# A change to a kernel

A Trainium2 kernel in raw Bass. Each change is traced through the code before it is run; then its result is given, and at the end why.

## The inputs

From the reference program:

~~~python
kernel_name = 'mk_dlrm_tower_d1_rec_r8_b3b5a1'
~~~

The reference program's inputs, by name, type and shape:

~~~text
dense_ctx: float32 [2048, 16]
ids: int32 [2048, 32]
tbl_0: float32 [1250, 16]
tbl_1: float32 [1250, 16]
tbl_2: float32 [1000, 16]
tbl_3: float32 [1000, 16]
tbl_4: float32 [125000, 16]
tbl_5: float32 [1000, 16]
tbl_6: float32 [12500, 16]
tbl_7: float32 [12500, 16]
tbl_8: float32 [12500, 16]
tbl_9: float32 [12500, 16]
tbl_10: float32 [1250, 16]
tbl_11: float32 [12500, 16]
tbl_12: float32 [12500, 16]
tbl_13: float32 [125000, 16]
tbl_14: float32 [125000, 16]
tbl_15: float32 [125000, 16]
tbl_16: float32 [1000, 16]
tbl_17: float32 [125000, 16]
tbl_18: float32 [125000, 16]
tbl_19: float32 [125000, 16]
tbl_20: float32 [125000, 16]
tbl_21: float32 [125000, 16]
tbl_22: float32 [12500, 16]
tbl_23: float32 [125000, 16]
tbl_24: float32 [12500, 16]
tbl_25: float32 [12500, 16]
tbl_26: float32 [1000, 16]
tbl_27: float32 [1000, 16]
tbl_28: float32 [1250, 16]
tbl_29: float32 [12500, 16]
tbl_30: float32 [1250, 16]
tbl_31: float32 [125000, 16]
W_top1: float32 [512, 512]
b_top1: float32 [512]
W_top2: float32 [512, 256]
b_top2: float32 [256]
W_top3: float32 [256, 1]
~~~

## The kernel

This version passes the check below. Lines that stand in the diff are not repeated here, as marked.

~~~python
from collections import namedtuple
from contextlib import ExitStack
import concourse.bass as bass
from concourse import mybir
P = 128
TILES = 2
SLOTS = 2 * TILES
PRODS = 2
ROUND = float(3 * 2 ** 22)
F32 = mybir.dt.float32
BF16 = mybir.dt.bfloat16
F16 = mybir.dt.float16
I32 = mybir.dt.int32
ALU = mybir.AluOpType
ACT = mybir.ActivationFunctionType
# ... lines 16 to 27 stand in the diff
    return signals * (turn + 1 + buffers)
def dlrm_tower(nc, kinds, dense, ids, ids_by_half, looked_tables, gathered_tables, consts, w1, b1, w2, b2, w3,
               identity, out):
    B, F = ids.shape
    D = gathered_tables[0].shape[1]
    TERMS = D // 2
    KINDS = len(kinds)
    LOOKED = sum(k.fields for k in kinds)
    GATHERED = F - LOOKED
    N1, N2 = w1.shape[1], w2.shape[1]
    ND = dense.shape[1]
    HALF = P * TILES
# ... lines 40 to 49 stand in the diff
        def psum(name, shape):
            return ctx.enter_context(nc.psum_tensor(name, shape, F32))
        def sem(name):
            return ctx.enter_context(nc.semaphore(name))
        def sems(name, n):
            return [sem(f"{name}{i}") for i in range(n)]
        idx = sb("idx", [P, SLOTS, GATHERED], I32)
        idx_looked = sb("idx_looked", [P, B // P, LOOKED], I32)
        emb = sb("emb", [P, SLOTS, F * D])
        dense_sb = sb("dense_sb", [P, B // P, ND])
        prod = sb("prod", [P, PRODS, D, PAIRS + ND])
        zT = sb("zT", [P, K1, HALF])
        h1 = sb("h1", [P, K2, HALF])
        h2 = sb("h2", [P, K3, HALF])
        y = sb("y", [1, B])
        w1_sb = sb("w1_sb", [P, K1, N1])
        w2_sb = sb("w2_sb", [P, K2, N2])
        w3_sb = sb("w3_sb", [P, K3])
        b1_sb = sb("b1_sb", [P, K2])
        b2_sb = sb("b2_sb", [P, K3])
        ident = sb("ident", [P, P])
        const = sb("const", [P, consts.shape[1]])
        rows_in = sb("rows_in", [HALVES * LOOKED, HALF], I32)
        scaled_rows = sb("scaled_rows", [HALVES * LOOKED, HALF])
# ... lines 74 to 80 stand in the diff
        picked = [sb(f"picked_{k.name}", [P, k.fields * k.inner, D]) for k in kinds]
        block_of = sb("block_of", [P, B // P, LOOKED])
        within = sb("within", [P, B // P, LOOKED])
        prod_flat = prod[:, :, :, :].rearrange("p b d q -> p (b d q)")
        raw, at = [], 0
        for k in kinds:
            size = k.fields * k.outer * k.inner * D
            raw.append(prod_flat[0:k.rows, at:at + size].rearrange("p (a c) -> p a c", c=k.inner * D))
            at += size
        tables = []
        for n, k in enumerate(kinds):
            lot = k.fields if k.outer * k.inner < P // 2 else 1
            tables += [(n, slice(f * k.outer, (f + lot) * k.outer)) for f in range(0, k.fields, lot)]
        zT_ps = [psum(f"zT_ps{i}", [P, K1, P]) for i in range(2)]
        mlp_ps = [psum(f"mlp_ps{i}", [P, 512]) for i in range(2)]
        y_ps = psum("y_ps", [1, HALF])
        rows_ps = [psum(f"rows_ps_{k.name}", [P, k.fields * k.inner * D]) for k in kinds]
        weights_loaded = sem("weights_loaded")
        const_loaded = sem("const_loaded")
        ids_loaded = sem("ids_loaded")
        tables_loaded = sems("tables_loaded", len(tables))
        high_made = sem("high_made")
        rest_made = sem("rest_made")
        middle_made = sem("middle_made")
        low_made = sem("low_made")
        blocks_found = sem("blocks_found")
        within_found = sem("within_found")
        masks_made = sem("masks_made")
        rows_in_loaded = sem("rows_in_loaded")
        rows_scaled = sem("rows_scaled")
        numbers_made = sem("numbers_made")
# ... lines 112 to 125 stand in the diff
        zT_copied = sem("zT_copied")
        h1_made = sem("h1_made")
        h1_relu = sem("h1_relu")
        h2_made = sem("h2_made")
        h2_relu = sem("h2_relu")
        y_made = sem("y_made")
# ... lines 132 to 137 stand in the diff
                sp.dma_start(idx[:, s, :], ids[bass.ds(row, P), LOOKED:]).then_inc(idx_loaded[s], 16)
            load_idx(0, 0)
            sp.dma_start(rows_in[:, :], ids_by_half).then_inc(rows_in_loaded, 16)
            sp.dma_start(const[:, :], consts).then_inc(const_loaded, 16)
            sp.dma_start(idx_looked[:, :, :], ids.rearrange("(t p) f -> p t f", p=P)[:, :, 0:LOOKED]
# ... lines 143 to 231 stand in the diff
                nc.scalar.copy(parts[n][0:kinds[n].rows, field, 1, :], raw[n][:, field, :]).then_inc(middle_made, 1)
# ... lines 233 to 247 stand in the diff
            middle(len(tables) - 1)
            act.wait_ge(weights_loaded, 16 * 6)
            with act.Fori(0, GROUPS - 1) as g:
# ... lines 251 to 258 stand in the diff
                for k in kinds:
                    f = slice(k.first, k.first + k.fields)
                    nc.vector.tensor_scalar(within[:, :, f], idx_looked[:, :, f], -(k.inner - 1) / 2, 1.0 / k.inner,
                                            ALU.add, ALU.mult).then_inc(blocks_found, 1)
                dve.wait_ge(blocks_found, KINDS)
                nc.vector.tensor_scalar(block_of[:, :, :], within[:, :, :], ROUND, ROUND,
                                        ALU.add, ALU.subtract).then_inc(blocks_found, 1)
                dve.wait_ge(blocks_found, KINDS + 1)
                for k in kinds:
                    f = slice(k.first, k.first + k.fields)
                    nc.vector.scalar_tensor_tensor(within[:, :, f], block_of[:, :, f], -float(k.inner),
                                                   idx_looked[:, :, f], ALU.mult, ALU.add).then_inc(within_found, 1)
                dve.wait_ge(within_found, KINDS)
                for n, k in enumerate(kinds):
                    shape = [P, B // P, k.fields, k.inner]
                    nc.vector.tensor_tensor(
                        mask[n][:, :, :, :],
                        within[:, :, k.first:k.first + k.fields].unsqueeze(3).to_broadcast(shape),
                        const[:, IOTA:IOTA + k.inner].unsqueeze(1).unsqueeze(1).to_broadcast(shape),
                        ALU.is_equal).then_inc(masks_made, 1)
            def number_blocks():
                c = const[0:HALVES * LOOKED, :]
                nc.vector.tensor_scalar(scaled_rows[:, :], rows_in[:, :], c[:, 1:2], c[:, 2:3],
                                        ALU.mult, ALU.add).then_inc(rows_scaled, 1)
                dve.wait_ge(rows_scaled, 1)
                nc.vector.tensor_scalar(numbers[:, :], scaled_rows[:, :], ROUND, ROUND,
                                        ALU.add, ALU.subtract).then_inc(numbers_made, 1)
            def split_tables():
                for i in range(len(tables) + 1):
                    if i < len(tables):
                        n, lot = tables[i]
                        dve.wait_ge(high_made, i + 1)
                        nc.vector.tensor_tensor(raw[n][:, lot, :], raw[n][:, lot, :],
                                                parts[n][0:kinds[n].rows, lot, 0, :],
                                                ALU.subtract).then_inc(rest_made, 1)
                    if i:
                        n, lot = tables[i - 1]
                        dve.wait_ge(middle_made, i)
# ... lines 297 to 310 stand in the diff
                    dve.wait_ge(looked_up[n], done(tile, 1, SLOTS))
                    dve.wait_ge(selected, KINDS * tile + n + 1)
                    at_tile = mask[n][:, bass.ds(tile, 1), :, :].rearrange("p t f a -> p (t f a)")
                    nc.vector.tensor_tensor(
# ... lines 315 to 357 stand in the diff
            number_blocks()
            dve.wait_ge(ids_loaded, 16)
            make_masks()
            split_tables()
# ... lines 362 to 373 stand in the diff
                if s + 1 < SLOTS:
                    select(GROUPS - 1, s + 1)
        @block.tensor
        def _(pe):
            def look_up(g, s):
# ... lines 379 to 388 stand in the diff
                            for part in range(3):
                                last = nc.tensor.matmul(
                                    rows_ps[n][:, f * k.inner * D:(f + 1) * k.inner * D],
                                    hot[n][0:k.rows, s // TILES, a, f, cols],
                                    parts[n][0:k.rows, f * k.outer + a, part, :],
                                    start=(a == 0 and part == 0), stop=(a == k.outer - 1 and part == 2))
# ... lines 395 to 430 stand in the diff
                                  *((n, SLOTS) for n in looked_up)):
                pe.sem_inc(signal, count)
            pe.wait_ge(low_made, len(tables))
            look_up(0, 0)
            look_up(0, 1)
            pe.wait_ge(weights_loaded, 16 * 6)
            with pe.Fori(0, GROUPS - 1) as g:
                for s in range(SLOTS):
# ... lines 439 to 451 stand in the diff
    for rows, most, outer in LOOK_UP:
        fields = [f for f, n in enumerate(row_counts) if n == rows][:most]
        partitions = next(p for p in range(P, 0, -1) if rows % (p * outer) == 0)
        kinds.append(Kind(str(rows), len(fields), len(order), partitions, outer, rows // (partitions * outer),
                          column))
        column += outer
        order += fields
    return kinds, order + [f for f in range(len(row_counts)) if f not in order]
def kernel(**inputs):
    import numpy as np
    import concourse.bacc as bacc
    from concourse.bass_utils import run_bass_kernel_spmd
    nc = bacc.Bacc("TRN2", target_bir_lowering=False, num_devices=1)
    arrays = {}
    def dram(name, a):
        a = np.ascontiguousarray(a)
        arrays[name] = a
        return nc.dram_tensor(name, a.shape, mybir.dt.from_np(a.dtype), kind="ExternalInput").ap()
    B, F = inputs["ids"].shape
    kinds, order = plan([inputs[f"tbl_{f}"].shape[0] for f in range(F)])
    looked = sum(k.fields for k in kinds)
    partition = np.arange(P)
    scale, shift = np.zeros(P), np.zeros(P)
    for k in kinds:
        fields = (partition % looked >= k.first) & (partition % looked < k.first + k.fields)
        scale[fields] = 1 / k.inner
        shift[fields] = -(k.inner - 1) / (2 * k.inner)
    columns = [np.ones(P), scale, shift]
    for k in kinds:
# ... lines 481 to 492 stand in the diff
    rows += range(pairs, w1.shape[0])
    def by_partition(v):
# ... lines 495 to 502 stand in the diff
               looked_tables, gathered_tables, dram("consts", consts), dram("w1", w1[rows]),
               dram("b1", by_partition(inputs["b_top1"])), dram("w2", inputs["W_top2"]),
               dram("b2", by_partition(inputs["b_top2"])), dram("w3", by_partition(inputs["W_top3"])),
               dram("identity", np.eye(P, dtype=np.float32)), out)
    return run_bass_kernel_spmd(nc, [arrays], core_ids=[0]).results[0]["out"]
~~~

## The check

Each version is built for the chip and then run in the instruction-level simulator with its race detector on. The run must end, and the outputs must be finite and agree with the reference within bounds. A version can fail by a data race, a semaphore race, a deadlock, NaN or inf, wrong values, a read of memory that it has not written, or a refusal by the build. The simulator fills memory that was never written with NaN and refuses most reads of bytes that still belong to an earlier tile.

## Change 1, to the kernel above

~~~diff
--- before.py
+++ after.py
@@ -16,12 +16,30 @@
 AX_X = mybir.AxisListType.X
 Kind = namedtuple("Kind", "name fields first rows outer inner number")
 def pair_blocks(fields):
-    blocks, at, half = [], 0, fields // 2
-    while half:
-        blocks.append((half, at))
-        at += (fields // (2 * half)) * half * half
-        half //= 2
-    return blocks, at
+    portions, column = [], 0
+    def add(lower, upper, repeats, width, height):
+        nonlocal column
+        portions[-1].append((lower, upper, repeats, width, height, column))
+        column += repeats * width * height
+    half, quarter = fields // 2, fields // 4
+    for first, size in ((0, half), (half, quarter), (half + quarter, quarter)):
+        portions.append([])
+        if first:
+            add(0, first, 1, half, size)
+        if first > half:
+            add(half, first, 1, quarter, size)
+        width = size // 2
+        while width:
+            repeats = size // (2 * width)
+            if repeats < width:
+                for k in range(repeats):
+                    at = first + 2 * width * k
+                    add(at, at + width, 1, width, width)
+            else:
+                for j in range(width):
+                    add(first, first + width + j, repeats, width, 1)
+            width //= 2
+    return portions, column
 def free(turn, signals=1):
     return signals * (turn + 1)
 def done(turn, signals=1, buffers=1):
@@ -40,10 +58,11 @@
     HALVES = B // HALF
     GROUPS = B // (P * SLOTS)
     K1, K2, K3 = w1.shape[0] // P, N1 // P, N2 // P
-    blocks, PAIRS = pair_blocks(F)
-    STEPS = sum(k.outer for k in kinds)
+    portions, PAIRS = pair_blocks(F)
+    ENDS = (F // 2, F // 2 + F // 4, F)
+    COLUMNS = [blocks[0][-1] for blocks in portions] + [PAIRS]
     IOTA = consts.shape[1] - max(k.inner for k in kinds)
-    assert PAIRS + ND == w1.shape[0] and STEPS % 2 == 0
+    assert PAIRS + ND == w1.shape[0] and kinds[-1].outer % 2 == 0
     with ExitStack() as ctx:
         def sb(name, shape, dt=F32):
             return ctx.enter_context(nc.sbuf_tensor(name, shape, dt))
@@ -74,7 +93,7 @@
         numbers = sb("numbers", [HALVES * LOOKED, HALF], F16)
         numbers_dram = nc.dram_tensor("numbers_dram", (HALVES * LOOKED, HALF), F16, kind="Internal").ap()
         wide = sb("wide", [P, 2, LOOKED, HALF], F16)
-        dist = sb("dist", [P, 2, max(k.fields for k in kinds), HALF], BF16)
+        dist = sb("dist", [P, 2, kinds[-1].fields, HALF], BF16)
         hot = [sb(f"hot_{k.name}", [P, 2, k.outer, k.fields, HALF], BF16) for k in kinds]
         parts = [sb(f"parts_{k.name}", [P, k.fields * k.outer, 3, k.inner * D], BF16) for k in kinds]
         mask = [sb(f"mask_{k.name}", [P, B // P, k.fields, k.inner]) for k in kinds]
@@ -112,14 +131,14 @@
         numbers_stored = sem("numbers_stored")
         wide_loaded = sems("wide_loaded", 2)
         dist_made = sem("dist_made")
-        hot_made = sem("hot_made")
+        hot_made = sems("hot_made", KINDS)
         looked_up = sems("looked_up", KINDS)
         masked = sems("masked", KINDS)
         selected = sem("selected")
         idx_loaded = sems("idx_loaded", SLOTS)
         dense_loaded = sem("dense_loaded")
         gather_begun = sem("gather_begun")
-        gathered = sems("gathered", SLOTS)
+        gathered = [sems(f"gathered{s}_", 3) for s in range(SLOTS)]
         multiplied = sems("multiplied", SLOTS)
         halved = sem("halved")
         summed = sem("summed")
@@ -132,6 +151,11 @@
         y_copied = sem("y_copied")
         y_stored = sem("y_stored")
         block = ctx.enter_context(nc.Block())
+        def load_wide(queue, q, half):
+            numbers_by_half = numbers_dram.rearrange("(h f) n -> h (f n)", f=LOOKED)
+            queue.dma_start(wide[:, q, :, :].rearrange("p f n -> p (f n)"),
+                            numbers_by_half[bass.ds(half, 1), :].to_broadcast([P, LOOKED * HALF])
+                            ).then_inc(wide_loaded[q], 16)
         @block.sync
         def _(sp):
             def load_idx(s, row):
@@ -143,89 +167,82 @@
                          ).then_inc(ids_loaded, 16)
             for i, (n, lot) in enumerate(tables):
                 k = kinds[n]
-                for f in range(lot.start // k.outer, lot.stop // k.outer):
-                    table = looked_tables[n][f].rearrange("(p a c) d -> p a (c d)", p=k.rows, a=k.outer)
-                    for p in (slice(0, k.rows // 16 * 16), slice(k.rows // 16 * 16, k.rows)):
-                        sp.dma_start(raw[n][p, f * k.outer:(f + 1) * k.outer, :], table[p, :, :]
-                                     ).then_inc(tables_loaded[i], 16)
+                for p in (slice(0, k.rows // 16 * 16), slice(k.rows // 16 * 16, k.rows)):
+                    sp.dma_start(raw[n][p, lot, :], looked_tables[n][p, lot, :]).then_inc(tables_loaded[i], 16)
             for s in range(1, SLOTS):
                 load_idx(s, s * P)
             sp.dma_start(dense_sb[:, :, :], dense.rearrange("(t p) n -> p t n", p=P)).then_inc(dense_loaded, 16)
             with sp.Fori(1, GROUPS) as g:
                 for s in range(SLOTS):
-                    sp.wait_ge(gathered[s], 16 * GATHERED * g)
+                    for n, begin in enumerate((LOOKED, *ENDS[:-1])):
+                        sp.wait_ge(gathered[s][n], 16 * (ENDS[n] - begin) * g)
                     load_idx(s, (g * SLOTS + s) * P)
+                    if s % TILES == 0:
+                        q = s // TILES
+                        for n, k in enumerate(kinds):
+                            sp.wait_ge(hot_made[n], k.outer * (2 * g + q - 1) + 2)
+                        load_wide(sp, q, 2 * g + q)
         @block.gpsimd
         def _(pool):
             with pool.Fori(0, GROUPS) as g:
                 for s in range(SLOTS):
-                    pool.wait_ge(multiplied[s], free(g))
+                    pool.wait_ge(multiplied[s], free(g, 2))
                     pool.wait_ge(idx_loaded[s], 16 * (g + 1))
                     pool.sem_inc(gather_begun, 1)
                     for i in range(GATHERED):
                         f = LOOKED + i
+                        portion = sum(f >= end for end in ENDS)
                         nc.gpsimd.indirect_dma_start(
                             emb[:, s, f * D:(f + 1) * D], None, gathered_tables[i],
-                            bass.IndirectOffsetOnAxis(ap=idx[:, s, i:i + 1], axis=0)).then_inc(gathered[s], 16)
+                            bass.IndirectOffsetOnAxis(ap=idx[:, s, i:i + 1], axis=0)).then_inc(gathered[s][portion], 16)
         @block.scalar
         def _(act):
-            def load_wide(q, half):
-                numbers_by_half = numbers_dram.rearrange("(h f) n -> h (f n)", f=LOOKED)
-                act.dma_start(wide[:, q, :, :].rearrange("p f n -> p (f n)"),
-                              numbers_by_half[bass.ds(half, 1), :].to_broadcast([P, LOOKED * HALF])
-                              ).then_inc(wide_loaded[q], 16)
-            def one_hot(g, q, n, begin, end):
-                k, half = kinds[n], 2 * g + q
-                step = sum(j.outer for j in kinds[:n])
+            def one_hot(g, q):
+                n, half = KINDS - 1, 2 * g + q
+                k = kinds[n]
                 def distance(a):
-                    act.wait_ge(hot_made, STEPS * half + free(step + a))
-                    nc.scalar.activation(dist[0:k.rows, (step + a) % 2, 0:k.fields, :],
+                    act.wait_ge(hot_made[n], free(k.outer * half + a))
+                    nc.scalar.activation(dist[0:k.rows, a % 2, :, :],
                                          wide[0:k.rows, q, k.first:k.first + k.fields, :], ACT.Abs,
                                          bias=const[0:k.rows, k.number + a:k.number + a + 1]).then_inc(dist_made, 1)
                 act.wait_ge(wide_loaded[q], 16 * (g + 1))
                 act.wait_ge(looked_up[n], free(half, TILES))
-                distance(begin)
-                for a in range(begin, end):
-                    if a + 1 < end:
+                distance(0)
+                for a in range(k.outer):
+                    if a + 1 < k.outer:
                         distance(a + 1)
-                    act.wait_ge(dist_made, STEPS * (half - 2) + step + a + 1)
-                    nc.scalar.activation(hot[n][0:k.rows, q, a, :, :], dist[0:k.rows, (step + a) % 2, 0:k.fields, :],
-                                         ACT.Relu, bias=const[0:k.rows, 0:1], scale=-1.0).then_inc(hot_made, 1)
+                    act.wait_ge(dist_made, k.outer * (half - 2) + a + 1)
+                    nc.scalar.activation(hot[n][0:k.rows, q, a, :, :], dist[0:k.rows, a % 2, :, :],
+                                         ACT.Relu, bias=const[0:k.rows, 0:1], scale=-1.0).then_inc(hot_made[n], 1)
+            def copy_sums(tile, s):
+                act.wait_ge(summed, done(tile, 1, PRODS))
+                nc.scalar.copy(zT[:, :, (s % TILES) * P:(s % TILES + 1) * P], zT_ps[s % 2][:, :, :]
+                               ).then_inc(zT_copied, 1)
+            def layers(turn, sample, cols):
+                width = cols.stop - cols.start
+                act.wait_ge(h2_made, free(turn, K3))
+                for m in range(K2):
+                    act.wait_ge(h1_made, free(turn, K2) + m + 1)
+                    nc.scalar.activation(h1[:, m, cols], mlp_ps[m % 2][:, cols], ACT.Relu,
+                                         bias=b1_sb[:, m:m + 1]).then_inc(h1_relu, 1)
+                act.wait_ge(y_made, free(turn))
+                for m in range(K3):
+                    act.wait_ge(h2_made, free(turn, K3) + m + 1)
+                    nc.scalar.activation(h2[:, m, cols], mlp_ps[m % 2][:, cols], ACT.Relu,
+                                         bias=b2_sb[:, m:m + 1]).then_inc(h2_relu, 1)
+                act.wait_ge(y_made, done(turn))
+                nc.scalar.copy(y[:, bass.ds(sample, width)], y_ps[0:1, cols]).then_inc(y_copied, 1)
+                act.wait_ge(y_copied, done(turn))
+                act.dma_start(out[bass.ds(sample, width), :].rearrange("b o -> o b"),
+                              y[:, bass.ds(sample, width)]).then_inc(y_stored, 16)
             def half_work(g, q, ahead):
                 half = 2 * g + q
-                last = KINDS - 1
-                outer = kinds[last].outer
+                act.wait_ge(h1_made, free(half, K2))
+                copy_sums(TILES * half, 0)
                 if ahead:
-                    act.wait_ge(hot_made, done(STEPS * (half + 1) - 1, 1, 2))
-                    load_wide(q, half + 2)
-                act.wait_ge(h1_made, free(half, K2))
-                for i in range(TILES):
-                    s = q * TILES + i
-                    act.wait_ge(summed, done(g * SLOTS + s, 1, PRODS))
-                    nc.scalar.copy(zT[:, :, i * P:(i + 1) * P], zT_ps[s % 2][:, :, :]).then_inc(zT_copied, 1)
-                    if ahead and i == 0:
-                        for n in range(last):
-                            one_hot(g + 1, q, n, 0, kinds[n].outer)
-                        one_hot(g + 1, q, last, 0, outer // 2)
-                act.wait_ge(h2_made, free(half, K3))
-                for m in range(K2):
-                    act.wait_ge(h1_made, free(half, K2) + m + 1)
-                    nc.scalar.activation(h1[:, m, :], mlp_ps[m % 2][:, 0:HALF], ACT.Relu,
-                                         bias=b1_sb[:, m:m + 1]).then_inc(h1_relu, 1)
-                act.wait_ge(y_made, free(half))
-                for m in range(K3):
-                    act.wait_ge(h2_made, free(half, K3) + m + 1)
-                    nc.scalar.activation(h2[:, m, :], mlp_ps[m % 2][:, 0:HALF], ACT.Relu,
-                                         bias=b2_sb[:, m:m + 1]).then_inc(h2_relu, 1)
-                act.wait_ge(y_made, done(half))
-                nc.scalar.copy(y[:, bass.ds(half * HALF, HALF)], y_ps[0:1, :]).then_inc(y_copied, 1)
-                act.wait_ge(y_copied, done(half))
-                act.dma_start(out[bass.ds(half * HALF, HALF), :].rearrange("b o -> o b"),
-                              y[:, bass.ds(half * HALF, HALF)]).then_inc(y_stored, 16)
-                if ahead:
-                    one_hot(g + 1, q, last, outer // 2, outer)
-            for signal, count in ((hot_made, 2), (zT_copied, 2), (h1_relu, K2), (h2_relu, K3), (y_copied, 1)):
-                act.sem_inc(signal, count)
+                    one_hot(g + 1, q)
+                copy_sums(TILES * half + 1, 1)
+                layers(half, half * HALF, slice(0, HALF))
             def middle(i):
                 n, field = tables[i]
                 act.wait_ge(rest_made, i + 1)
@@ -233,15 +250,15 @@
             act.wait_ge(numbers_made, 1)
             act.dma_start(numbers_dram, numbers[:, :]).then_inc(numbers_stored, 16)
             act.wait_ge(numbers_stored, 16)
-            load_wide(0, 0)
-            load_wide(1, 1)
+            load_wide(act, 0, 0)
+            load_wide(act, 1, 1)
             for tensor, source in ((ident[:, :], identity), (b1_sb[:, :], b1), (b2_sb[:, :], b2), (w3_sb[:, :], w3),
                                    (w1_sb[:, :, :], w1.rearrange("(c p) n -> p c n", p=P)),
                                    (w2_sb[:, :, :], w2.rearrange("(c p) n -> p c n", p=P))):
                 act.dma_start(tensor, source).then_inc(weights_loaded, 16)
             for i, (n, field) in enumerate(tables):
                 k = kinds[n]
-                act.wait_ge(tables_loaded[i], 32 * (field.stop - field.start) // k.outer)
+                act.wait_ge(tables_loaded[i], 32)
                 nc.scalar.copy(parts[n][0:k.rows, field, 0, :], raw[n][:, field, :]).then_inc(high_made, 1)
                 if i:
                     middle(i - 1)
@@ -251,8 +268,11 @@
                 half_work(g, 0, True)
                 half_work(g, 1, True)
             half_work(GROUPS - 1, 0, False)
-            half_work(GROUPS - 1, 1, False)
-            act.wait_ge(y_stored, 16 * 2 * GROUPS)
+            act.wait_ge(h1_made, free(HALVES - 1, K2))
+            for i in range(TILES):
+                copy_sums(TILES * (HALVES - 1) + i, i)
+                layers(HALVES - 1 + i, (HALVES - 1) * HALF + i * P, slice(i * P, (i + 1) * P))
+            act.wait_ge(y_stored, 16 * (HALVES - 1 + TILES))
         @block.vector
         def _(dve):
             def make_masks():
@@ -297,14 +317,15 @@
                         nc.vector.tensor_tensor(parts[n][0:kinds[n].rows, lot, 2, :], raw[n][:, lot, :],
                                                 parts[n][0:kinds[n].rows, lot, 1, :],
                                                 ALU.subtract).then_inc(low_made, 1)
-            def one_hot(half):
-                dve.wait_ge(wide_loaded[half], 16)
-                for n, k in enumerate(kinds):
+            def one_hot(g, q, some):
+                dve.wait_ge(wide_loaded[q], 16 * (g + 1))
+                for n, k in enumerate(some):
+                    dve.wait_ge(looked_up[n], free(2 * g + q, TILES))
                     for a in range(k.outer):
-                        nc.vector.tensor_scalar(hot[n][0:k.rows, half, a, :, :],
-                                                wide[0:k.rows, half, k.first:k.first + k.fields, :],
+                        nc.vector.tensor_scalar(hot[n][0:k.rows, q, a, :, :],
+                                                wide[0:k.rows, q, k.first:k.first + k.fields, :],
                                                 const[0:k.rows, k.number + a:k.number + a + 1], 0.0,
-                                                ALU.add, ALU.is_equal).then_inc(hot_made, 1)
+                                                ALU.add, ALU.is_equal).then_inc(hot_made[n], 1)
             def select(g, s):
                 tile = g * SLOTS + s
                 for n, k in enumerate(kinds):
@@ -315,43 +336,52 @@
                         picked[n][:, :, :], rows_ps[n][:, :].rearrange("p (a d) -> p a d", d=D),
                         at_tile.unsqueeze(2).to_broadcast([P, k.fields * k.inner, D]),
                         ALU.mult).then_inc(masked[n], 1)
-                dve.wait_ge(multiplied[s], free(g))
+                dve.wait_ge(multiplied[s], free(g, 2))
                 for n, k in enumerate(kinds):
                     dve.wait_ge(masked[n], done(tile))
                     nc.vector.reduce_sum(
                         emb[:, s, k.first * D:(k.first + k.fields) * D].rearrange("p (f d) -> p f d", d=D),
                         picked[n][:, :, :].rearrange("p (f a) d -> p f d a", a=k.inner),
                         AX_X).then_inc(selected, 1)
-            def multiply(s, half, at):
-                n = F // (2 * half)
-                e = emb[:, s, :].rearrange("p (b u j d) -> p b u j d", b=n, u=2, j=half)
-                o = prod[:, s % PRODS, :, at:at + n * half * half].rearrange(
-                    "p d (b j i) -> p b j i d", b=n, j=half, i=half)
-                if n < half:
-                    for b in range(n):
-                        low = e[:, b, 0, :, :].unsqueeze(1).to_broadcast([P, half, half, D])
-                        high = e[:, b, 1, :, :].unsqueeze(2).to_broadcast([P, half, half, D])
-                        last = nc.vector.tensor_tensor(o[:, b, :, :, :], low, high, ALU.mult)
+            def multiply(s, lower, upper, repeats, width, height, column):
+                o = prod[:, s % PRODS, :, column:column + repeats * width * height]
+                if repeats == 1:
+                    shape = [P, height, width, D]
+                    low = fields_of(s, lower, width).unsqueeze(1).to_broadcast(shape)
+                    high = fields_of(s, upper, height).unsqueeze(2).to_broadcast(shape)
+                    o = o.rearrange("p d (j i) -> p j i d", j=height)
                 else:
-                    for j in range(half):
-                        high = e[:, :, 1, j, :].unsqueeze(2).to_broadcast([P, n, half, D])
-                        last = nc.vector.tensor_tensor(o[:, :, j, :, :], e[:, :, 0, :, :], high, ALU.mult)
-                return last
+                    span = 2 * width * repeats
+                    first = lower // span * span
+                    low = fields_of(s, first, span).rearrange("p (r i) d -> p r i d", r=repeats)[:, :, 0:width, :]
+                    j = upper - first
+                    high = fields_of(s, first, span).rearrange("p (r i) d -> p r i d", r=repeats)[:, :, j:j + 1, :]
+                    high = high.to_broadcast([P, repeats, width, D])
+                    o = o.rearrange("p d (r i) -> p r i d", r=repeats)
+                return nc.vector.tensor_tensor(o, low, high, ALU.mult)
+            def fields_of(s, first, count):
+                return emb[:, s, first * D:(first + count) * D].rearrange("p (f d) -> p f d", d=D)
+            def halve(s, begin, end):
+                terms = prod[:, s % PRODS, :, begin:end]
+                nc.vector.tensor_tensor(terms[:, 0:TERMS, :], terms[:, 0:TERMS, :], terms[:, TERMS:, :],
+                                        ALU.add).then_inc(halved, 1)
             def pairs(g, s):
                 tile = g * SLOTS + s
                 dve.wait_ge(summed, free(tile))
                 at_tile = dense_sb[:, bass.ds(tile, 1), :].rearrange("p t n -> p (t n)")
                 nc.vector.tensor_copy(prod[:, s % PRODS, 0, PAIRS:], at_tile)
                 dve.wait_ge(selected, done(tile, KINDS))
-                dve.wait_ge(gathered[s], 16 * GATHERED * (g + 1))
-                for half, at in blocks:
-                    last = multiply(s, half, at)
-                last.then_inc(multiplied[s], 1)
-                dve.wait_ge(multiplied[s], done(g))
-                terms = prod[:, s % PRODS, :, 0:PAIRS]
-                nc.vector.tensor_tensor(terms[:, 0:TERMS, :], terms[:, 0:TERMS, :], terms[:, TERMS:, :],
-                                        ALU.add).then_inc(halved, 1)
-            for signal, count in ((selected, KINDS), *((m, 1) for m in (*masked, *multiplied))):
+                begin = LOOKED
+                for n, blocks in enumerate(portions):
+                    dve.wait_ge(gathered[s][n], 16 * (ENDS[n] - begin) * (g + 1))
+                    begin = ENDS[n]
+                    for b in blocks:
+                        last = multiply(s, *b)
+                    if n:
+                        last.then_inc(multiplied[s], 1)
+                        dve.wait_ge(multiplied[s], free(g, 2) + n)
+                        halve(s, COLUMNS[n] if n > 1 else 0, COLUMNS[n + 1])
+            for signal, count in ((selected, KINDS), *((h, 2) for h in hot_made), *((m, 1) for m in masked), *((m, 2) for m in multiplied)):
                 dve.sem_inc(signal, count)
             dve.wait_ge(const_loaded, 16)
             dve.wait_ge(rows_in_loaded, 16)
@@ -362,12 +392,14 @@
             dve.wait_ge(dense_loaded, 16)
             dve.wait_ge(masks_made, KINDS)
             dve.wait_ge(low_made, len(tables))
-            one_hot(0)
+            one_hot(0, 0, kinds)
             select(0, 0)
-            one_hot(1)
+            one_hot(0, 1, kinds)
             with dve.Fori(0, GROUPS - 1) as g:
                 for s in range(SLOTS):
                     pairs(g, s)
+                    if s % TILES == 0:
+                        one_hot(g + 1, s // TILES, kinds[:-1])
                     select(g + (s + 1) // SLOTS, (s + 1) % SLOTS)
             for s in range(SLOTS):
                 pairs(GROUPS - 1, s)
@@ -379,10 +411,8 @@
                 tile = g * SLOTS + s
                 half = 2 * g + s // TILES
                 cols = slice((s % TILES) * P, (s % TILES + 1) * P)
-                steps = 0
                 for n, k in enumerate(kinds):
-                    steps += k.outer
-                    pe.wait_ge(hot_made, 2 + STEPS * half + steps)
+                    pe.wait_ge(hot_made[n], k.outer * (half + 1) + 2)
                     pe.wait_ge(masked[n], free(tile))
                     for f in range(k.fields):
                         for a in range(k.outer):
@@ -395,36 +425,36 @@
                     last.then_inc(looked_up[n], 1)
             def sum_pairs(g, s):
                 tile = g * SLOTS + s
-                pe.wait_ge(halved, tile + 1)
                 pe.wait_ge(zT_copied, free(tile))
                 for c in range(K1):
+                    pe.wait_ge(halved, 2 * tile + (1 if (c + 1) * P <= COLUMNS[2] else 2))
                     for d in range(TERMS):
                         n = P if d == 0 else min(P, PAIRS - c * P)
                         last = nc.tensor.matmul(
                             zT_ps[s % 2][0:n, c, :], prod[:, s % PRODS, d, c * P:c * P + n], ident[:, :],
                             start=(d == 0), stop=(d == TERMS - 1), is_transpose=True)
                 last.then_inc(summed, 1)
-            def layers(half):
-                pe.wait_ge(zT_copied, done(TILES * half + TILES - 1, 1, 2))
+            def layers(turn, last_tile, cols):
+                pe.wait_ge(zT_copied, done(last_tile, 1, 2))
                 for m in range(K2):
                     if m >= 2:
-                        pe.wait_ge(h1_relu, free(half, K2) + m - 1)
+                        pe.wait_ge(h1_relu, free(turn, K2) + m - 1)
                     else:
-                        pe.wait_ge(h2_relu, free(half, K3))
+                        pe.wait_ge(h2_relu, free(turn, K3))
                     for c in range(K1):
-                        last = nc.tensor.matmul(mlp_ps[m % 2][:, 0:HALF], w1_sb[:, c, m * P:(m + 1) * P], zT[:, c, :],
-                                                start=(c == 0), stop=(c == K1 - 1))
+                        last = nc.tensor.matmul(mlp_ps[m % 2][:, cols], w1_sb[:, c, m * P:(m + 1) * P],
+                                                zT[:, c, cols], start=(c == 0), stop=(c == K1 - 1))
                     last.then_inc(h1_made, 1)
                 for m in range(K3):
-                    pe.wait_ge(h1_relu, done(half, K2))
+                    pe.wait_ge(h1_relu, done(turn, K2))
                     for c in range(K2):
-                        last = nc.tensor.matmul(mlp_ps[m % 2][:, 0:HALF], w2_sb[:, c, m * P:(m + 1) * P], h1[:, c, :],
-                                                start=(c == 0), stop=(c == K2 - 1))
+                        last = nc.tensor.matmul(mlp_ps[m % 2][:, cols], w2_sb[:, c, m * P:(m + 1) * P],
+                                                h1[:, c, cols], start=(c == 0), stop=(c == K2 - 1))
                     last.then_inc(h2_made, 1)
-                pe.wait_ge(h2_relu, done(half, K3))
-                pe.wait_ge(y_copied, free(half))
+                pe.wait_ge(h2_relu, done(turn, K3))
+                pe.wait_ge(y_copied, free(turn))
                 for c in range(K3):
-                    last = nc.tensor.matmul(y_ps[0:1, :], w3_sb[:, c:c + 1], h2[:, c, :],
+                    last = nc.tensor.matmul(y_ps[0:1, cols], w3_sb[:, c:c + 1], h2[:, c, cols],
                                             start=(c == 0), stop=(c == K3 - 1))
                 last.then_inc(y_made, 1)
             for signal, count in ((summed, PRODS), (h1_made, K2), (h2_made, K3), (y_made, 1),
@@ -439,13 +469,16 @@
                     sum_pairs(g, s)
                     look_up(g + (s + 2) // SLOTS, (s + 2) % SLOTS)
                     if s % TILES == TILES - 1:
-                        layers(2 * g + s // TILES)
+                        layers(2 * g + s // TILES, g * SLOTS + s, slice(0, HALF))
             for s in range(SLOTS):
                 sum_pairs(GROUPS - 1, s)
                 if s + 2 < SLOTS:
                     look_up(GROUPS - 1, s + 2)
-                if s % TILES == TILES - 1:
-                    layers(2 * (GROUPS - 1) + s // TILES)
+                if s == TILES - 1:
+                    layers(HALVES - 2, TILES * (HALVES - 1) - 1, slice(0, HALF))
+                if s >= TILES:
+                    layers(HALVES - 1 + s - TILES, SLOTS * (GROUPS - 1) + s,
+                           slice((s - TILES) * P, (s - TILES + 1) * P))
 LOOK_UP = ((1000, 32, 2), (1250, 32, 2), (12500, 2, 10))
 def plan(row_counts):
     kinds, order, column = [], [], 3
@@ -481,12 +514,12 @@
         columns += [-(partition * k.outer + a) for a in range(k.outer)]
     columns += [np.full(P, b) for b in range(max(k.inner for k in kinds))]
     consts = np.stack(columns, axis=1).astype(np.float32)
-    blocks, pairs = pair_blocks(F)
+    portions, pairs = pair_blocks(F)
     rows = []
-    for half, _ in blocks:
-        for lower in range(0, F, 2 * half):
-            for b in range(lower + half, lower + 2 * half):
-                for a in range(lower, lower + half):
+    for lower, upper, repeats, width, height, _ in (b for blocks in portions for b in blocks):
+        for at in range(0, 2 * width * repeats, 2 * width):
+            for b in range(upper + at, upper + at + height):
+                for a in range(lower + at, lower + at + width):
                     i, j = sorted((order[a], order[b]))
                     rows.append(i * F - i * (i + 1) // 2 + j - i - 1)
     w1 = np.asarray(inputs["W_top1"])
@@ -495,8 +528,11 @@
         return np.asarray(v).reshape(-1, P).T
     ids = np.asarray(inputs["ids"])[:, order]
     ids_by_half = ids[:, :looked].reshape(-1, P * TILES, looked).transpose(0, 2, 1).reshape(-1, P * TILES)
-    looked_tables = [[dram(f"table_{f}", inputs[f"tbl_{f}"]) for f in order[k.first:k.first + k.fields]]
-                     for k in kinds]
+    looked_tables = [
+        dram(f"tables_{k.name}", np.concatenate(
+            [np.asarray(inputs[f"tbl_{f}"]).reshape(k.rows, k.outer, -1) for f in order[k.first:k.first + k.fields]],
+            axis=1))
+        for k in kinds]
     gathered_tables = [dram(f"table_{f}", inputs[f"tbl_{f}"]) for f in order[looked:]]
     out = nc.dram_tensor("out", (B, 1), F32, kind="ExternalOutput").ap()
     dlrm_tower(nc, kinds, dram("dense", inputs["dense_ctx"]), dram("ids", ids), dram("ids_by_half", ids_by_half),
~~~

### Trace

**Step 1. Hunks in order.**
- `pair_blocks` now returns three portions of six-field blocks and a column total.
- `COLUMNS` and `ENDS` are new. `STEPS` goes. The parity assert is on `kinds[-1].outer`.
- `dist` shrinks to the last kind's fields.
- `hot_made` becomes one semaphore per kind. `gathered` becomes three per slot.
- `load_wide` moves to block scope and takes a queue.
- SP: table loads come two per lot. Gather waits go per portion. `wide` is reloaded for later halves.
- Pool: `multiplied` is waited as `free(g, 2)`, and the increment goes to `gathered[s][portion]`.
- ACT: `one_hot` does only the last kind. `copy_sums` and `layers` are split out. The loop of `act.sem_inc(signal, count)` is removed.
- ACT prologue and tail: `tables_loaded` waits 32, and the last half runs per tile.
- DVE: `one_hot(g, q, some)`, `multiply`, `fields_of`, `halve` and `pairs` change, and so does the credit loop.
- PE: `look_up`, `sum_pairs` and `layers` waits change, with a split tail.
- Host: the order of `w1` rows and the concatenated tables.

**Step 2. Table loads.** The host array per kind is `[rows, fields*outer, inner*D]`, from `reshape(k.rows, k.outer, -1)` joined on axis 1. The load `raw[n][p, lot, :]` from `looked_tables[n][p, lot, :]` matches in shape, and a row index (p·outer + a)·inner + c agrees with the old rearrange. With 1000 rows and outer 2, `partitions` is 125, so the slices are 0:112 and 112:125. Two DMAs at 16 give 32, and ACT waits 32. The counts agree.

**Step 3. `hot_made[n]` with two incrementing engines.** Take the last kind, outer 10. DVE credits 2, then makes 10 for half 0 (12) and 10 for half 1 (22). PE waits `k.outer * (half + 1) + 2`: 12, then 22. Could ACT's first increments for half 2 satisfy PE's wait for 22? `distance(0)` waits `free(20)` = 21 and `distance(1)` waits 22, and both precede the first Relu. So every DVE increment lands before ACT's first. No ambiguity follows.

`dist` slot `a % 2` is rewritten only after the count reaches 10·half + a + 1, which with credit 2 means the Relu two steps back has finished. `dist_made` waits 10·(half−2) + a + 1, which is ACT's own count.

**Step 4. `wide` reload on SP.** At g = 1, q = 0 the wait is outer·1 + 2 for every kind: half 0 of each one-hot is complete, so readers of `wide[:, 0]` have finished. ACT then waits `wide_loaded[0]` ≥ 32 at its call `one_hot(1, 0)`, as does DVE. The first contents came through `numbers_stored` before `load_wide(act, ...)`. This is ordered.

**Step 5. `hot` overwrite.** DVE and ACT wait `looked_up[n]` ≥ `free(half, TILES)` = 2(half+1). The credit is `SLOTS` = 4 from PE. Half 2 needs 6, so two look-ups are done, both of half 0. Halves 0 and 1 need 2 and 4, met by PE's credit.

**Step 6. `multiplied` and `halve`.** Credit is 2, and two increments come per turn (n = 1, 2). The wait `free(g, 2) + n` at g = 0 is 3, then 4. Pool waits 2, then 4 at g = 1. The counts agree. `halve` covers columns 0 to `COLUMNS[2]` at n = 1, then the rest at n = 2, so `halved` rises by 2 per tile. PE waits `2 * tile + 1` for a chunk ending within `COLUMNS[2]`, else `2 * tile + 2`. `halved` has no credit and needs none.

**Step 7. Removed credits on ACT.** The old block had `for signal, count in ((hot_made, 2), (zT_copied, 2), (h1_relu, K2), (h2_relu, K3), (y_copied, 1)):` with `act.sem_inc(signal, count)`. The waits that depend on them:
- `zT_copied`: PE `pe.wait_ge(zT_copied, free(tile))`, and `done(last_tile, 1, 2)` in `layers`.
- `h1_relu`: `free(turn, K2) + m - 1` and `done(turn, K2)`.
- `h2_relu`: `free(turn, K3)` and `done(turn, K3)`.
- `y_copied`: PE `free(turn)`, ACT `done(turn)`.

All of these still count the credit: `done` adds a buffer term, and `free(0)` is 1 rather than 0.

Are the credits issued elsewhere? The new DVE loop lists `selected`, `hot_made`, `masked` and `multiplied`. PE's loop lists `summed`, `h1_made`, `h2_made`, `y_made` and `looked_up`. Pool's and SP's printed bodies have no such increment for these four. The ACT block is wholly printed: old lines 143 to 231 in one hunk, 232 in the kernel text, 233 to 247 in the next hunk, then 248 to 258. No added line there credits `zT_copied`, `h1_relu`, `h2_relu` or `y_copied`. Only `hot_made` moved, to DVE.

**Step 8. The first trip.** PE: credits, `low_made`, `look_up(0, 0)`, `look_up(0, 1)`, `weights_loaded`, then `sum_pairs(0, 0)`. Its first instruction is `pe.wait_ge(zT_copied, free(tile))`, which is 1 for tile 0. `zT_copied` is 0.

Who raises it? Only `copy_sums`, through `nc.scalar.copy(zT...).then_inc(zT_copied, 1)`. Its first call is in `half_work(0, 0, True)`: `act.wait_ge(h1_made, free(half, K2))` passes on PE's credit K2, then `act.wait_ge(summed, done(tile, 1, PRODS))` needs 0+1+2 = 3. PE's credit gives 2. The third comes from `last.then_inc(summed, 1)` at the end of `sum_pairs(0, 0)`, which sits behind PE's own wait.

So PE waits for ACT's copy and ACT waits for PE's sum. No other engine touches either semaphore, and the cycle closes on every schedule.

**Step 9. Who else stops.** DVE's `pairs(0, 2)` waits `summed` ≥ 3 and stalls too. Pool and SP follow. The run cannot reach `y_stored`.

**Step 10. Anything earlier?** `multiply` operands are four-dimensional, with matched `[P, height, width, D]` or `[P, repeats, width, D]` shapes. `fields_of` is defined before any call runs. `dist` only shrinks. No build refusal shows in the printed lines. The prologue through `select(0, 0)` is ordered by `wide_loaded`, `looked_up`, `masked` and `hot_made`, together with the load, split and mask semaphores such as `low_made` and `masks_made`, and nothing there races.

**Step 11. Weighing.** The new counts for `hot_made`, `gathered`, `multiplied` and `halved` hold together. The four credits dropped with the ACT loop do not. The first tile's `zT_copied` ≥ 1 against `summed` ≥ 3 is a certain cycle, met before any output is written. The forecast is a hang on the first group, with PE in `sum_pairs(0, 0)` and ACT in `copy_sums(0, 0)`.

Verdict before the run: it deadlocks (chance of passing: 3 in 100).

### Result

The version deadlocked.

~~~text
DeadlockException: Deadlock detected!
simulate(): machine quiescent with 6 timeline(s) still parked — deadlock:
  Core 0: ACT waits for PE, PE waits for ACT.
  The program has branches, so an instruction said to be still to come may never run.
  Core 0: ACT is stuck at I-475 (TensorCopy, kernel.py:219): summed (Sem154) is 2 and must be >= 3. PE I-1786 (Matmult, kernel.py:433) would add 1, but comes 33 instructions after I-3159, where PE is stuck; 7 more instructions would add to it.
  Core 0: PE is stuck at I-3159 (FusedRegOps, just before kernel.py:433): zT_copied (Sem155) is 0 and must be >= 1. ACT I-475 (TensorCopy, kernel.py:219) would add 1, but ACT is stuck at it; 7 more instructions would add to it.
  Core 0: SP is stuck at I-3115 (FusedRegOps, just before kernel.py:156): hot_made2 (Sem123) is 22 and must be >= 32. ACT I-507 (Activation, kernel.py:215) would add 1, but comes 8 instructions after I-475, where ACT is stuck; 19 more instructions would add to it.
  Core 0: PL is stuck at I-308 (EventSemaphore, just before kernel.py:195): multiplied2 (Sem151) is 2 and must be >= 4. DVE I-1152 (TensorTensor, kernel.py:361) would add 1, but comes 27 instructions after I-1089, where DVE is stuck; 3 more instructions would add to it.
  Core 0: DVE is stuck at I-1089 (RegisterAlu, just before kernel.py:335): looked_up0 (Sem124) is 6 and must be >= 7. PE I-1834 (Matmult, kernel.py:420) would add 1, but comes 71 instructions after I-3159, where PE is stuck; 5 more instructions would add to it.
~~~

## Trying a fix

Steps 7 and 8 found it: `summed` 2 against 3 on ACT, `zT_copied` 0 against 1 on PE. DVE's `looked_up0` 6 against 7 is `select(0, 2)`, which corrects step 9's `pairs(0, 2)`. ACT must again credit all four semaphores; `hot_made` stays credited by DVE.

~~~diff
--- before.py
+++ after.py
@@ -244,4 +244,6 @@
                 copy_sums(TILES * half + 1, 1)
                 layers(half, half * HALF, slice(0, HALF))
+            for signal, count in ((zT_copied, 2), (h1_relu, K2), (h2_relu, K3), (y_copied, 1)):
+                act.sem_inc(signal, count)
             def middle(i):
                 n, field = tables[i]
~~~

With credit 2, PE passes `zT_copied` ≥ 1 and its first sum raises `summed` to 3, so ACT's copy can run. The other credits let the first `layers` pass `free(turn, K3)` and `free(turn)`, and keep `done` exact. Crediting `hot_made` again would release waits early, so it is left out. The remaining risk is a fault past the first tile, in the `wide` reloads or the split tail; their counts agree on recounting. Chance of passing: 91 in 100.

The patched version passed the check.

The pass confirms that ACT's four credits were what the version lacked, with `hot_made` still credited by DVE. The patch cures the fault and gives up no part of the change: the waits are untouched and no order is added. The check covered the `wide` reloads, the portioned gathers and the split tail only as part of the whole version, and the patched version was not run on a chip.

## Why change 1 failed

The rule comes from the code: a wait whose threshold counts the free buffers needs its starting credit. Before the change, the deleted ACT loop with `act.sem_inc(signal, count)` supplied it. The dependencies themselves are unsatisfiable, so a chip would hang as well; the Trainium skill's page "Debugging Trainium Hangs" lists unsatisfiable semaphore waits as a cause.

The trace in hindsight. The forecast of a deadlock was right, and by the real cause. Steps 7 and 8 decided it.

Step 8 is false in "No other engine touches either semaphore": DVE runs `dve.wait_ge(summed, free(tile))`; what holds is that no other engine increments them.

Step 9 is false in "DVE's `pairs(0, 2)` waits `summed` ≥ 3 and stalls too": DVE stops earlier, in `select(0, 2)`, short of one look-up.

The deadlocked run agrees with step 3 on `hot_made2`, which stood at 22 after DVE's two halves. It could not settle the ordering claims of steps 4 to 6 for later turns, since PE, ACT and DVE stopped in the first group while Pool and SP had moved past it. The patched version runs those turns with the same waits, and the check found no fault in them.

To carry over. When a change rewrites an engine's body or moves one semaphore's starting credit to another engine, list every semaphore in the deleted credit loop and find its new increment, or check that its waits no longer count the credit.
